# A change to a kernel

A Trainium2 kernel in raw Bass. Each change is traced through the code before it is run; then its result is given, and at the end why.

## The inputs

The reference program's inputs, by name, type and shape:

~~~text
x: float32 [4, 1024, 1024]
ctx_2048: float32 [4, 1024, 1024]
g_xattn: float32 [1]
g_ffn: float32 [1]
L0_xattn_Wq: float32 [1024, 1024]
L0_xattn_bq: float32 [1024]
L0_xattn_Wk: float32 [1024, 1024]
L0_xattn_bk: float32 [1024]
L0_xattn_Wv: float32 [1024, 1024]
L0_xattn_bv: float32 [1024]
L0_xattn_Wo: float32 [1024, 1024]
L0_xattn_bo: float32 [1024]
L0_ffn_w_gate: float32 [1024, 64]
L0_ffn_w_shared_up: float32 [1024, 512]
L0_ffn_w_shared_down: float32 [256, 1024]
L0_ffn_w_up: float32 [64, 1024, 256]
L0_ffn_w_down: float32 [64, 128, 1024]
~~~

## The kernel

This version passes the check below. Parts that the changes do not touch are left out, as marked.

~~~python
from contextlib import ExitStack
import concourse.bass as bass
from concourse import mybir
F32 = mybir.dt.float32
F16 = mybir.dt.float16
BF16 = mybir.dt.bfloat16
I32 = mybir.dt.int32
U32 = mybir.dt.uint32
ALU = mybir.AluOpType
ACT = mybir.ActivationFunctionType
AX_X = mybir.AxisListType.X
P = 128
N = 4096
D = 1024
H = 16
HD = D // H
KC = D // P
EPS = 1e-5
SCALE = 64.0
NEG = -1e30
BLK = 256
NBLK = N // BLK
TOK = P // H
QUAD = 4
PEELED = 3
NQ = BLK // (TOK * QUAD)
NT = N // P
E = 64
TOPK = 6
CAP = 512
TPE = CAP // P
HR = 128
HS = 256
class Step:
    def __init__(self, base, register=None, factor=0):
        self.base, self.register, self.factor = base, register, factor
    def plus(self, n):
        return Step(self.base + n, self.register, self.factor)
    def half(self):
        return Step(self.base // 2, self.register, self.factor // 2)
    def times(self, per, extra=0):
        n = self.base * per + extra
        return max(n, 0) if self.register is None else self.register * (self.factor * per) + n
# ... lines 44 to 49 stand in the diff
    for q, s in enumerate(SLOT):
        for stage, lag in (("weighted", 4), ("turned", 3), ("values", 1), ("scores", 0)):
# ... lines 52 to 58 stand in the diff
            return ctx.enter_context(nc.sbuf_tensor(name, shape, dt))
        def ps(name, shape, dt=F32):
# ... lines 61 to 68 stand in the diff
        xt_hi = sb("xt_hi", [P, KC, BLK], F16)
        xt_lo = sb("xt_lo", [P, KC, BLK], F16)
        ct_hi = sb("ct_hi", [P, KC, BLK], F16)
        ct_lo = sb("ct_lo", [P, KC, BLK], F16)
        qkv = sb("qkv", [P, 2, 3, P, H], F32)
        probs = sb("probs", [P, 2, QUAD, P], F32)
        probs_t = sb("probs_t", [P, 2, QUAD, P], F32)
        values = sb("values", [P, 2, QUAD, HD], F32)
# ... lines 77 to 80 left out
        rstd = sb("rstd", [P, 2], F32)
        power = sb("power", [P, 1], F32)
# ... lines 83 to 90 stand in the diff
        probs_ps = ps("probs_ps", [P, QUAD, P])
# ... lines 92 to 97 stand in the diff
        consts_made = sem("consts_made")
        x_landed = sem("x_landed")
# ... lines 100 to 105 left out
        x_turned = sem("x_turned")
        xt_hi_made = sem("xt_hi_made")
        xt_lo_made = sem("xt_lo_made")
        ct_hi_made = sem("ct_hi_made")
        ct_made = sem("ct_made")
        projected = sem("projected")
# ... lines 112 to 117 stand in the diff
        probs_made = sem("probs_made")
        probs_turned = sem("probs_turned")
        probs_kept = sem("probs_kept")
        values_turned = sem("values_turned")
        values_kept = sem("values_kept")
        attn_made = sem("attn_made")
# ... lines 124 to 129 stand in the diff
            for b in range(1, PEELED):
                step(Step(b), True, True, True)
            with eng.Fori(0, (NBLK - 1 - PEELED) // 2) as j:
                for r in range(2):
                    step(Step(PEELED + r, j, 2), True, True, True)
            step(Step(NBLK - 1), True, True, False)
            step(Step(NBLK), False, True, False)
        with nc.Block() as block:
            @block.sync
            def _(sp):
                sp.dma_start(bias[:], b_qkv).then_inc(bias_landed, 16)
                def load_x(b):
                    sp.wait_ge(x_turned, b.times(2))
                    sp.sem_inc(apart, 1)
                    sp.dma_start(x_in[:], x[bass.ds(b.times(BLK), BLK), :].rearrange("(a p) d -> p a d", p=P)
                                 ).then_inc(x_landed, 16)
                def load_ctx(b):
                    sp.wait_ge(ct_made, b.times(1))
                    sp.sem_inc(apart, 1)
                    sp.dma_start(c_in[:], ctx_t[:, bass.ds(b.times(BLK), BLK)].rearrange("(k p) t -> p k t", p=P)
                                 ).then_inc(c_landed, 16)
                def store(b):
                    sp.wait_ge(attn_kept, b.times(NQ, NQ))
                    sp.sem_inc(apart, 1)
                    par = b.base % 2
                    sp.dma_start(attn_dram[bass.ds(b.times(P), P), :],
# ... lines 156 to 170 stand in the diff
                for par in range(2):
                    sp.wait_ge(attn_stored[par], 16 * NBLK // 2)
# ... lines 173 to 190 stand in the diff
                    pool.tensor_scalar(veps[:, t:t + 1], moments[:, t, 1:2], EPS, None, ALU.add).then_inc(veps_made, 1)
                    pool.wait_ge(veps_made, b.times(2, t + 1))
                    pool.sem_inc(apart, 1)
                    pool.wait_ge(x_normed, b.times(2, t - 1))
                    pool.tensor_tensor(rstd[:, t:t + 1], veps[:, t:t + 1], power[:], ALU.pow).then_inc(rstd_made, 1)
                def split_ctx(b):
                    pool.wait_ge(ct_hi_made, b.times(1, 1))
                    pool.tensor_tensor(ct_lo[:], c_in[:], ct_hi[:], ALU.subtract).then_inc(ct_made, 1)
# ... lines 199 to 204 left out
                def first():
# ... lines 206 to 217 left out
                steps(pool, first, step)
            @block.scalar
            def _(act):
                def split_ctx(b):
# ... lines 222 to 227 stand in the diff
                    act.activation(xt_hi[:, :, t * P:(t + 1) * P], turn_ps[:], ACT.Copy).then_inc(xt_hi_made, 1)
                def keep(b, n):
                    par, part, head = b.base % 2, n // KC, 2 * (n % KC)
                    act.wait_ge(projected, b.times(CHUNKS, n + 1))
                    if n == 0:
                        act.wait_ge(attn_made, b.times(NQ, -NQ))
                    for half in range(2):
                        last = act.activation(qkv[half * HD:(half + 1) * HD, par, part, :, head],
                                              proj_ps[n % 2][0:HD, half * P:(half + 1) * P], ACT.Identity,
                                              bias=bias[0:HD, n:n + 1], scale=1.0 / SCALE)
                    last.then_inc(even_kept, 1)
                def exps(a, q):
                    act.wait_ge(max_made, a.times(NQ, q + 1))
# ... lines 241 to 247 stand in the diff
                def keep_probs(a, q):
                    act.wait_ge(probs_turned, a.times(NQ, q + 1))
# ... lines 250 to 259 stand in the diff
                def step(b, proj, attend, more):
# ... lines 261 to 268 stand in the diff
                                    exps(b.plus(-1), q)
                                if stage == "turned":
                                    keep_probs(b.plus(-1), q)
                        if more and n in TURN:
                            turn(b.plus(1), TURN.index(n))
                steps(act, first, step)
            @block.vector
            def _(dve):
                def moment(b, t):
                    dve.wait_ge(x_landed, b.times(16, 16))
                    for half in range(2):
                        last = dve.bn_stats(stats[:, t, half, :], x_in[:, t, half * 512:(half + 1) * 512])
# ... lines 281 to 289 left out
                def turn(b, t):
                    dve.wait_ge(xt_hi_made, b.times(2, t + 1))
                    dve.tensor_tensor(xt_lo[:, :, t * P:(t + 1) * P], turn_ps[:], xt_hi[:, :, t * P:(t + 1) * P],
                                      ALU.subtract).then_inc(xt_lo_made, 1)
                def keep(b, n):
                    par, part, head = b.base % 2, n // KC, 2 * (n % KC) + 1
                    dve.wait_ge(projected, b.times(CHUNKS, n + 1))
                    if n == 0:
                        dve.wait_ge(attn_made, b.times(NQ, -NQ))
                    for half in range(2):
                        last = dve.tensor_scalar(qkv[half * HD:(half + 1) * HD, par, part, :, head],
# ... lines 301 to 310 stand in the diff
                    dve.wait_ge(probs_made, a.times(NQ, q - 1))
                    dve.reciprocal(rsums[:, q % 2, :], sums[:, q % 2, :]).then_inc(rsum_made, 1)
                def keep_values(a, q):
                    dve.wait_ge(values_turned, a.times(NQ, q + 1))
                    dve.wait_ge(attn_made, a.times(NQ, q - 1))
                    dve.tensor_copy(values[:, q % 2], values_ps).then_inc(values_kept, 1)
                def keep_attn(a, q):
# ... lines 318 to 322 left out
                    for r in range(2):
                        last = dve.tensor_copy(attn[r * HD:(r + 1) * HD, par, half, :, t0:t0 + TOK * QUAD],
                                               got[:, r])
                    last.then_inc(attn_kept, 1)
                def first():
                    for t in range(2):
# ... lines 329 to 346 stand in the diff
                                    inverses(b.plus(-1), q)
# ... lines 348 to 362 left out
            def _(pe):
                def turn(b, t):
                    pe.wait_ge(x_normed, b.times(2, t + 1))
                    pe.wait_ge(xt_lo_made, b.times(2, t))
                    if b.base >= 2:
                        ahead = sum(s + 1 <= TURN[t] for s in SLOT)
                        pe.wait_ge(values_kept, b.plus(-2).times(NQ, ahead))
                    for k in range(KC):
                        last = pe.transpose(turn_ps[:, k, :], x_in[:, t, k * P:(k + 1) * P], ident[:])
                    last.then_inc(x_turned, 1)
                def project(b, n):
                    part, o = n // KC, n % KC
                    if n == 0:
# ... lines 376 to 387 stand in the diff
                    last.then_inc(projected, 1)
                def rows(q):
                    half = q % 2
                    return slice(half * HD, (half + 1) * HD)
                def group(a, part, q, g):
                    t0 = ((q // 2) * QUAD + g) * TOK
                    return qkv[rows(q), a.base % 2, part, t0:t0 + TOK, :].rearrange("d t h -> d (t h)")
                def scores(a, q):
# ... lines 396 to 408 stand in the diff
                    ahead = a.plus(2).times(2, sum(SLOT[q] + 1 > n for n in TURN))
                    pe.wait_ge(xt_lo_made, min(ahead, 2 * NBLK) if isinstance(ahead, int) else ahead)
                    pe.sem_inc(apart, 1)
                    for g in range(QUAD):
                        last = pe.transpose(values_ps[:, g, :], group(a, 2, q, g), ident[rows(q), rows(q)])
                    last.then_inc(values_turned, 1)
                def turn_probs(a, q):
                    pe.wait_ge(probs_made, a.times(NQ, q + 1))
                    pe.wait_ge(probs_kept, a.times(NQ, q))
                    for g in range(QUAD):
                        last = pe.transpose(probs_ps[:, g, :], probs[:, q % 2, g, :], ident[:])
                    last.then_inc(probs_turned, 1)
                def weigh(a, q):
                    pe.wait_ge(probs_kept, a.times(NQ, q + 1))
                    pe.wait_ge(values_kept, a.times(NQ, q + 1))
                    pe.wait_ge(attn_kept, a.times(NQ, q))
                    for g in range(QUAD):
                        last = pe.matmul(attn_ps[:, g, :], values[:, q % 2, g, :], probs_t[:, q % 2, g, :],
# ... lines 427 to 436 stand in the diff
                            project(b, n)
                        if attend:
                            for stage, q in work_after(n):
                                {"scores": scores, "values": turn_values, "turned": turn_probs,
                                 "weighted": weigh}[stage](b.plus(-1), q)
# ... lines 442 to 448 stand in the diff
    with ExitStack() as ctx:
        def sb(name, shape, dt):
            return ctx.enter_context(nc.sbuf_tensor(name, shape, dt))
        def ps(name, shape, dt=F32):
            return ctx.enter_context(nc.psum_tensor(name, shape, dt))
        def sem(name):
# ... lines 455 to 461 stand in the diff
        stage_w = sb("stage_w", [P, 4, D], F32)
        bo_row = sb("bo_row", [P, D], F32)
        x_in = sb("rx_in", [P, 2, D], F32)
        a_in = sb("a_in", [P, 2, KC, P], F32)
        at = pair("at", [P, 2, KC, P])
        y = sb("y", [P, 2, D], F32)
# ... lines 468 to 503 left out
        turn_ps = ps("rturn_ps", [P, KC, P])
        up_ps = ps("up_ps", [P, 2 * HS])
        down_ps = ps("down_ps", [P, D])
# ... lines 507 to 509 left out
        consts_made = sem("consts_made")
        w_landed = [sem(f"w_landed{i}") for i in range(4)]
        w_hi_made = sem("w_hi_made")
        w_lo_made = sem("w_lo_made")
# ... lines 514 to 550 left out
        route_step = sem("route_step")
# ... lines 552 to 559 stand in the diff
        def steps(eng, first, step):
            first()
# ... lines 562 to 570 left out
        with nc.Block() as block:
            @block.sync
            def _(sp):
                def load(t):
                    par = t.base % 2
                    sp.wait_ge(y_made, t.times(1, -1))
                    sp.sem_inc(apart, 1)
                    sp.dma_start(x_in[:, par], x[bass.ds(t.times(P), P), :]).then_inc(x_landed[par], 16)
                    sp.wait_ge(at_lo_made, t.times(1, -1))
                    sp.sem_inc(apart, 1)
                    half = par
                    sp.dma_start(a_in[:, par].rearrange("p k t -> p (k t)"),
# ... lines 583 to 590 stand in the diff
                    sp.wait_ge(empty_made, 2)
                    sp.dma_start(table_dram.rearrange("(p c) o -> p (c o)", p=P),
                                 empty[:].rearrange("p c o -> p (c o)")).then_inc(table_cleared, 16)
                    sp.wait_ge(zeros_made, 1)
                    for i, spare in enumerate((rows_dram, out)):
                        sp.dma_start(spare[N:N + CAP, :].rearrange("(p a) d -> p a d", p=P),
                                     zeros[:].unsqueeze(1).broadcast_to([P, TPE, D])).then_inc(spare_cleared[i], 16)
# ... lines 598 to 834 left out
            def _(pe):
                def three(to, stationary, moving, chunks, these=None):
                    for c in these or range(chunks):
                        pe.matmul(to, stationary(0, c), moving(0, c), start=(c == 0), stop=False)
                        pe.matmul(to, stationary(0, c), moving(1, c), start=False, stop=False)
                        last = pe.matmul(to, stationary(1, c), moving(0, c), start=False, stop=(c == chunks - 1))
                    return last
                def project(t, half, these=None):
                    cols = slice(half * 512, (half + 1) * 512)
                    return three(o_ps[:, cols], lambda i, c: at[i][:, t.base % 2, c, :],
# ... lines 845 to 851 stand in the diff
                        pe.wait_ge(y_made, t.times(1))
                        project(t, 0)
                    if down_it:
# ... lines 855 to 857 left out
                        for c in range(HC):
                            last = pe.transpose(ht_ps[:, c, :], hidden[:, c * P:(c + 1) * P], ident[:])
# ... lines 860 to 902 left out
def expert_phase(nc, persistent, w_up, w_down, rows_dram, table_dram, out):
    ident, apart = persistent["ident"], persistent["apart"]
    with ExitStack() as ctx:
        def sb(name, shape, dt):
            return ctx.enter_context(nc.sbuf_tensor(name, shape, dt))
        def ps(name, shape, dt=F32):
            return ctx.enter_context(nc.psum_tensor(name, shape, dt))
        def sem(name):
            return ctx.enter_context(nc.semaphore("e_" + name))
# ... lines 912 to 915 left out
        rows = sb("rows", [P, 2 * TPE, D], F32)
        WU = KC * 2 * HR
# ... lines 918 to 920 left out
        w_hi = sb("ew_hi", [P, 2, WU + D], F16)
        w_lo = sb("ew_lo", [P, 2, WU + D], F16)
        xt_hi = sb("ext_hi", [P, 2, KC, CAP], F16)
        xt_lo = sb("ext_lo", [P, 2, KC, CAP], F16)
        gsig = sb("egsig", [P, CAP], F32)
        gated = sb("egated", [P, CAP], F32)
        hidden = sb("ehidden", [P, CAP], F32)
        h_hi = sb("h_hi", [P, 2, CAP], F16)
        h_lo = sb("h_lo", [P, 2, CAP], F16)
        outs = sb("outs", [P, TPE, D], F32)
# ... lines 931 to 942 stand in the diff
        turned = sem("turned")
        xt_hi_made = sem("xt_hi_made")
        xt_lo_made = sem("xt_lo_made")
# ... lines 946 to 952 left out
        down_made = sem("down_made")
# ... lines 954 to 959 stand in the diff
            first()
            for e in range(4):
                step(Step(e), True, e >= 1)
            with eng.Fori(0, (E - 6) // 2) as j:
# ... lines 964 to 968 left out
        with nc.Block() as block:
            @block.sync
            def _(sp):
                def load_w(e):
                    par = e.base % 2
                    for part in (UP, DOWN):
                        sp.wait_ge(w_lo_made[part], e.times(1, -1))
                        sp.sem_inc(apart, 1)
                    sp.dma_start(w_in[:, par, 0:WU].rearrange("p (k n) -> p k n", k=KC),
                                 w_up[bass.ds(e.times(D), D), :].rearrange("(k p) n -> p k n", p=P)
                                 ).then_inc(w_landed[UP][par], 16)
                    sp.dma_start(w_in[:, par, WU:WU + D], w_down[bass.ds(e.times(HR), HR), :]
                                 ).then_inc(w_landed[DOWN][par], 16)
                def first():
# ... lines 983 to 988 stand in the diff
                        load_w(e.plus(2))
                steps(sp, first, step)
            @block.gpsimd
# ... lines 992 to 999 stand in the diff
                    pool.wait_ge(index_made, e.times(1, 1))
                    pool.sem_inc(apart, 1)
                    for k in range(TPE):
# ... lines 1003 to 1009 stand in the diff
                    pool.wait_ge(right_kept, e.times(TPE, -TPE))
                    pool.sem_inc(apart, 1)
                    pool.tensor_copy(weight[:, e.base % 2, :], table[:, bass.ds(e.times(TPE), TPE), 1]
                                     ).then_inc(weight_made, 1)
                def add(e):
                    for k in range(TPE):
                        pool.wait_ge(rows_added[k], e.times(16))
                        pool.sem_inc(apart, 1)
# ... lines 1018 to 1044 left out
            def _(act):
                def split_w(e, part):
                    w = (slice(None), e.base % 2, part_cols[part])
                    act.wait_ge(w_landed[part][e.base % 2], e.half().times(16, 16))
                    if part == UP:
                        act.wait_ge(v_made, e.times(1, -1))
                    else:
                        act.wait_ge(down_made, e.times(2 * TPE, -2 * TPE))
                    act.activation(w_hi[w], w_in[w], ACT.Copy, scale=SCALE).then_inc(w_hi_made[part], 1)
                def split_h(e):
                    act.wait_ge(hidden_made, e.times(1, 1))
                    act.wait_ge(down_made, e.times(2 * TPE, -2 * TPE))
                    act.activation(h_hi[:, e.base % 2, :], hidden[:], ACT.Copy).then_inc(h_hi_made, 1)
                def turn(e, k):
# ... lines 1059 to 1065 stand in the diff
                    for k in range(TPE):
                        turn(Step(0), k)
                def step(e, up, down):
                    par = e.base % 2
                    for k in range(TPE):
                        if up and more(e, 1):
# ... lines 1072 to 1074 left out
                        if up and k == 1:
                            act.wait_ge(g_made, e.times(1, 1))
                            act.wait_ge(gated_made, e.times(1))
                            act.activation(gsig[:], g_ps[:], ACT.Sigmoid, scale=1.0 / SCALE).then_inc(gsig_made, 1)
                        if up and k == 2:
                            split_w(e, DOWN)
                    if down:
                        s = e.plus(-1)
                        for k in range(TPE):
                            act.wait_ge(down_made, s.times(2 * TPE, 2 * k + 1))
# ... lines 1085 to 1091 stand in the diff
                                split_h(e)
                    elif up:
                        split_h(e)
                steps(act, first, step)
            @block.vector
            def _(dve):
                def split_w(e, part):
                    w = (slice(None), e.base % 2, part_cols[part])
                    dve.wait_ge(w_hi_made[part], e.times(1, 1))
                    dve.scalar_tensor_tensor(w_lo[w], w_in[w], SCALE, w_hi[w], ALU.mult, ALU.subtract
                                             ).then_inc(w_lo_made[part], 1)
# ... lines 1103 to 1109 stand in the diff
                    dve.wait_ge(gated_made, e.times(1, 1))
                    dve.wait_ge(h_lo_made, e.times(1))
                    dve.tensor_tensor(hidden[:], gated[:], v_ps[:], ALU.mult).then_inc(hidden_made, 1)
                def split_h(e):
                    dve.wait_ge(h_hi_made, e.times(1, 1))
                    dve.tensor_tensor(h_lo[:, e.base % 2, :], hidden[:], h_hi[:, e.base % 2, :], ALU.subtract
                                      ).then_inc(h_lo_made, 1)
                def first():
# ... lines 1118 to 1120 left out
                def step(e, up, down):
                    par = e.base % 2
                    for k in range(TPE):
# ... lines 1124 to 1127 left out
                        if up and k == 2:
                            dve.wait_ge(gsig_made, e.times(1, 1))
                            dve.scalar_tensor_tensor(gated[:], g_ps[:], 1.0 / SCALE ** 2, gsig[:],
                                                     ALU.mult, ALU.mult).then_inc(gated_made, 1)
# ... lines 1132 to 1134 left out
                    if down:
                        s = e.plus(-1)
                        for k in range(TPE):
                            dve.wait_ge(down_made, s.times(2 * TPE, 2 * k + 2))
# ... lines 1139 to 1145 stand in the diff
                                split_h(e)
                    elif up:
                        split_h(e)
                steps(dve, first, step)
            @block.tensor
# ... lines 1151 to 1161 stand in the diff
                    out = (g_ps, v_ps)[part][:]
                    for c in range(half * KC // 2, (half + 1) * KC // 2):
                        at = c * 2 * HR + part * HR
                        wh, wl = (w[:, par, at:at + HR] for w in (w_hi, w_lo))
                        pe.matmul(out, wh, xt_hi[:, par, c, :], start=(c == 0), stop=False)
                        pe.matmul(out, wh, xt_lo[:, par, c, :], start=False, stop=False)
                        last = pe.matmul(out, wl, xt_hi[:, par, c, :], start=False, stop=(c == KC - 1))
                    if half == 1:
                        last.then_inc((g_made, v_made)[part], 1)
                def down_tile(s, k):
                    par = s.base % 2
# ... lines 1173 to 1182 stand in the diff
                        turn(Step(0), k)
                def step(e, up, down):
                    if up:
                        pe.wait_ge(w_lo_made[UP], e.times(1, 1))
                        pe.wait_ge(xt_lo_made, e.times(TPE, TPE))
# ... lines 1188 to 1200 left out
def gated_cross_attention_and_moe(nc, x, ctx_t, w_qkv, b_qkv, w_o, b_o, gains, w_gate, w_shared_up,
                                  w_shared_down, w_up, w_down, out):
    attn_dram = nc.dram_tensor("attn_dram", [NBLK * P, KC * BLK], F32, kind="Internal").ap()
    rows_dram = nc.dram_tensor("rows_dram", [N + CAP, D], F32, kind="Internal").ap()
    table_dram = nc.dram_tensor("table_dram", [E * CAP, 2], F32, kind="Internal").ap()
    with ExitStack() as ctx:
        def sb(name, shape, dt):
            return ctx.enter_context(nc.sbuf_tensor(name, shape, dt))
        persistent = {
            "ident": sb("ident", [P, P], F32),
            "gates": sb("gates", [P, 4], F32),
        }
        ident, gates = persistent["ident"], persistent["gates"]
        persistent["apart"] = apart = ctx.enter_context(nc.semaphore("apart"))
# ... lines 1215 to 1217 left out
        with nc.Block() as block:
            @block.sync
            def _(sp):
                sp.dma_start(gates[:, 2:4], gains.to_broadcast([P, 2])).then_inc(gains_landed, 16)
            @block.scalar
            def _(act):
# ... lines 1224 to 1226 left out
                act.activation(gates[:, 2:4], gates[:, 0:2], ACT.Copy, scale=1.0 / SCALE).then_inc(tanh_made, 1)
            @block.gpsimd
            def _(pool):
                pool.memset(ident[:], 0.0).then_inc(cleared, 1)
# ... lines 1231 to 1239 stand in the diff
    import concourse.bacc as bacc
    from concourse.bass_utils import run_bass_kernel_spmd
# ... lines 1242 to 1266 left out
~~~

## The check

Each version is built for the chip and then run in the instruction-level simulator with its race detector on. The run must end, and the outputs must be finite and agree with the reference within bounds. A version can fail by a data race, a semaphore race, a deadlock, NaN or inf, wrong values, a read of memory that it has not written, or a refusal by the build. The simulator fills memory that was never written with NaN and refuses most reads of bytes that still belong to an earlier tile.

## Change 1, to the kernel above

~~~diff
--- before.py
+++ after.py
@@ -44,6 +44,7 @@
 CHUNKS = 3 * KC
 SLOT = [0, 2, 5, 8, 10, 13, 16, 18]
 TURN = [12, 18]
+WO_SPLIT = 10
 STATS = [3, 4]
 def work_after(n):
     found = []
@@ -52,7 +53,7 @@
             if s + lag == n:
                 found.append((stage, q))
     return sorted(found, key=lambda f: f[1])
-def attention_phase(nc, persistent, x, ctx_t, w_qkv, b_qkv, attn_dram):
+def attention_phase(nc, persistent, wq_wo, x, ctx_t, w_qkv, b_qkv, w_o, attn_dram):
     ident, apart = persistent["ident"], persistent["apart"]
     with ExitStack() as ctx:
         def sb(name, shape, dt):
@@ -61,8 +62,10 @@
             return ctx.enter_context(nc.psum_tensor(name, shape, dt))
         def sem(name):
             return ctx.enter_context(nc.semaphore(name))
-        w_hi = sb("w_hi", [P, 3, KC, D], F16)
-        w_lo = sb("w_lo", [P, 3, KC, D], F16)
+        wk_wv = [sb(f"wk_wv_{part}", [P, 2, KC, D], F16) for part in ("hi", "lo")]
+        def weights(i):
+            return [wq_wo[i][:], wk_wv[i][:, 0], wk_wv[i][:, 1]]
+        w_hi, w_lo = weights(0), weights(1)
         bias = sb("bias", [P, 3 * KC], F32)
         x_in = sb("x_in", [P, 2, D], F32)
         c_in = sb("c_in", [P, KC, BLK], F32)
@@ -83,8 +86,8 @@
         neg_max = sb("neg_max", [P, 2, QUAD], F32)
         sums = sb("sums", [P, 2, QUAD], F32)
         rsums = sb("rsums", [P, 2, QUAD], F32)
-        own = sb("own", [TOK, P], BF16)
-        others = sb("others", [TOK, QUAD * P], BF16)
+        masked = sb("masked", [P, 2, QUAD, P], F32)
+        mask = sb("mask", [P, P], F32)
         turn_ps = ps("turn_ps", [P, KC, P])
         proj_ps = [ps(f"proj_ps{i}", [P, 512]) for i in range(2)]
         score_ps = [ps(f"score_ps{i}", [P, QUAD, P]) for i in range(2)]
@@ -92,6 +95,9 @@
         attn_ps = ps("attn_ps", [HD, QUAD, P])
         values_ps = turn_ps[:, 0:2, :].rearrange("p k (c d) -> p (k c) d", d=HD)
         w_landed = [sem(f"w_landed{i}") for i in range(4)]
+        wo_landed = [sem(f"wo_landed{i}") for i in range(4)]
+        wo_hi_made = sem("wo_hi_made")
+        wo_lo_made = sem("wo_lo_made")
         w_hi_made = sem("w_hi_made")
         w_lo_made = sem("w_lo_made")
         bias_landed = sem("bias_landed")
@@ -112,6 +118,7 @@
         even_kept = sem("even_kept")
         odd_kept = sem("odd_kept")
         scored = sem("scored")
+        masked_made = sem("masked_made")
         max_made = sem("max_made")
         exp_made = sem("exp_made")
         rsum_made = sem("rsum_made")
@@ -124,6 +131,8 @@
         attn_kept = sem("attn_kept")
         attn_stored = [sem(f"attn_stored{i}") for i in range(2)]
         stage_w = attn[:, :, :, :, :].rearrange("p a b k t -> p (a b) (k t)")
+        stage_wo = [x_in[:, i] for i in range(2)] + [
+            c_in[:, i * 4:(i + 1) * 4, :].rearrange("p k t -> p (k t)") for i in range(2)]
         def steps(eng, first, step):
             first()
             step(Step(0), True, False, True)
@@ -156,15 +165,26 @@
                                  attn[:, par].rearrange("p a k t -> p (a k t)")).then_inc(attn_stored[par], 16)
                 def first():
                     load_x(Step(0))
-                    load_ctx(Step(0))
                     for m in range(CHUNKS):
                         sp.wait_ge(w_lo_made, max(m - 3, 0))
-                        sp.sem_inc(apart, 1)
                         sp.dma_start(stage_w[:, m % 4, :], w_qkv[m * P:(m + 1) * P, :]).then_inc(w_landed[m % 4], 16)
+                        if m == KC - 1:
+                            load_ctx(Step(0))
+                        if m == CHUNKS // 2:
+                            load_x(Step(1))
+                def load_wo():
+                    sp.wait_ge(x_turned, 2 * NBLK)
+                    sp.wait_ge(ct_made, NBLK)
+                    for m in range(KC):
+                        sp.wait_ge(wo_lo_made, max(m - 3, 0))
+                        sp.dma_start(stage_wo[m % 4], w_o[m * P:(m + 1) * P, :]).then_inc(wo_landed[m % 4], 16)
                 def step(b, proj, attend, more):
                     if more:
-                        load_x(b.plus(1))
+                        if attend:
+                            load_x(b.plus(1))
                         load_ctx(b.plus(1))
+                    elif proj:
+                        load_wo()
                     if attend:
                         store(b.plus(-1))
                 steps(sp, first, step)
@@ -173,18 +193,14 @@
             @block.gpsimd
             def _(pool):
                 pool.memset(power[:], -0.5).then_inc(consts_made, 1)
-                pool.memset(own[:], 0.0).then_inc(consts_made, 1)
-                pool.memset(others[:], NEG).then_inc(consts_made, 1)
+                pool.memset(mask[:], 0.0).then_inc(consts_made, 1)
+                pool.wait_ge(consts_made, 2)
+                by_token = mask[:].rearrange("p (t h) -> p t h", h=H)
+                pool.affine_select(out=by_token, in_=by_token, compare_op=ALU.is_ge, fill=NEG, base=0,
+                                   pattern=[[-H, TOK], [0, H]], channel_multiplier=1).then_inc(consts_made, 1)
                 pool.wait_ge(consts_made, 3)
-                pool.affine_select(out=own[:].rearrange("k (t h) -> k t h", h=H),
-                                   in_=own[:].rearrange("k (t h) -> k t h", h=H),
-                                   compare_op=ALU.not_equal, fill=1.0, base=0,
-                                   pattern=[[-1, TOK], [0, H]], channel_multiplier=1).then_inc(consts_made, 1)
-                pool.affine_select(out=others[:].rearrange("k (g t h) -> k g t h", g=QUAD, h=H),
-                                   in_=others[:].rearrange("k (g t h) -> k g t h", g=QUAD, h=H),
-                                   compare_op=ALU.not_equal, fill=0.0, base=0,
-                                   pattern=[[0, QUAD], [-1, TOK], [0, H]],
-                                   channel_multiplier=1).then_inc(consts_made, 1)
+                pool.affine_select(out=by_token, in_=by_token, compare_op=ALU.is_ge, fill=NEG, base=H - 1,
+                                   pattern=[[H, TOK], [0, H]], channel_multiplier=-1).then_inc(consts_made, 1)
                 def deviation(b, t):
                     pool.wait_ge(moments_made, b.times(2, t + 1))
                     pool.sem_inc(apart, 1)
@@ -222,6 +238,14 @@
                     act.wait_ge(c_landed, b.times(16, 16))
                     act.wait_ge(projected, b.times(CHUNKS))
                     act.activation(ct_hi[:], c_in[:], ACT.Copy).then_inc(ct_hi_made, 1)
+                def split_w(m):
+                    act.wait_ge(w_landed[m % 4], 16 * (m // 4 + 1))
+                    act.activation(w_hi[m // KC][:, m % KC, :], stage_w[:, m % 4, :], ACT.Copy, scale=SCALE
+                                   ).then_inc(w_hi_made, 1)
+                def split_wo(m):
+                    act.wait_ge(projected, (NBLK - 1) * CHUNKS + KC)
+                    act.wait_ge(wo_landed[m % 4], 16 * (m // 4 + 1))
+                    act.activation(wq_wo[0][:, m, :], stage_wo[m % 4], ACT.Copy, scale=SCALE).then_inc(wo_hi_made, 1)
                 def turn(b, t):
                     act.wait_ge(x_turned, b.times(2, t + 1))
                     act.wait_ge(projected, b.times(CHUNKS, KC - CHUNKS))
@@ -241,7 +265,7 @@
                     act.wait_ge(probs_turned, a.times(NQ, q - 1))
                     act.wait_ge(rsum_made, a.times(NQ, q - 1))
                     for g in range(QUAD):
-                        last = act.activation(probs[:, q % 2, g, :], score_ps[q % 2][:, g, :], ACT.Exp,
+                        last = act.activation(probs[:, q % 2, g, :], masked[:, q % 2, g, :], ACT.Exp,
                                               bias=neg_max[:, q % 2, g:g + 1],
                                               accum_out=sums[:, q % 2, g:g + 1])
                     last.then_inc(exp_made, 1)
@@ -250,10 +274,8 @@
                     act.wait_ge(attn_made, a.times(NQ, q - 1))
                     act.activation(probs_t[:, q % 2], probs_ps[:], ACT.Copy).then_inc(probs_kept, 1)
                 def first():
-                    for m in range(CHUNKS):
-                        act.wait_ge(w_landed[m % 4], 16 * (m // 4 + 1))
-                        act.activation(w_hi[:, m // KC, m % KC, :], stage_w[:, m % 4, :], ACT.Copy, scale=SCALE
-                                       ).then_inc(w_hi_made, 1)
+                    for m in range(KC):
+                        split_w(m)
                     for t in range(2):
                         turn(Step(0), t)
                     act.wait_ge(bias_landed, 16)
@@ -261,8 +283,13 @@
                     if proj:
                         split_ctx(b)
                     for n in range(CHUNKS):
+                        if proj and not attend and n < KC:
+                            for m in (KC + 2 * n, KC + 2 * n + 1):
+                                split_w(m)
                         if proj:
                             keep(b, n)
+                        if proj and not more and 0 <= n - WO_SPLIT < KC:
+                            split_wo(n - WO_SPLIT)
                         if attend:
                             for stage, q in work_after(n):
                                 if stage == "scores":
@@ -301,10 +328,23 @@
                                                  proj_ps[n % 2][HD:P, half * P:(half + 1) * P],
                                                  1.0 / SCALE, bias[HD:P, n:n + 1], ALU.mult, ALU.add)
                     last.then_inc(odd_kept, 1)
+                def split_w(m):
+                    dve.wait_ge(w_hi_made, m + 1)
+                    dve.scalar_tensor_tensor(w_lo[m // KC][:, m % KC, :], stage_w[:, m % 4, :], SCALE,
+                                             w_hi[m // KC][:, m % KC, :], ALU.mult, ALU.subtract
+                                             ).then_inc(w_lo_made, 1)
+                def split_wo(m):
+                    dve.wait_ge(wo_hi_made, m + 1)
+                    dve.scalar_tensor_tensor(wq_wo[1][:, m, :], stage_wo[m % 4], SCALE, wq_wo[0][:, m, :],
+                                             ALU.mult, ALU.subtract).then_inc(wo_lo_made, 1)
                 def maxima(a, q):
                     dve.wait_ge(scored, a.times(NQ, q + 1))
                     dve.wait_ge(exp_made, a.times(NQ, q - 1))
-                    dve.tensor_reduce(neg_max[:, q % 2, :], score_ps[q % 2][:], AX_X, ALU.max, negate=True
+                    dve.tensor_tensor(masked[:, q % 2], score_ps[q % 2][:],
+                                      mask[:].unsqueeze(1).broadcast_to([P, QUAD, P]), ALU.add
+                                      ).then_inc(masked_made, 1)
+                    dve.wait_ge(masked_made, a.times(NQ, q + 1))
+                    dve.tensor_reduce(neg_max[:, q % 2, :], masked[:, q % 2], AX_X, ALU.max, negate=True
                                       ).then_inc(max_made, 1)
                 def inverses(a, q):
                     dve.wait_ge(exp_made, a.times(NQ, q + 1))
@@ -329,18 +369,21 @@
                         moment(Step(0), t)
                     for t in range(2):
                         norm(Step(0), t)
-                    for m in range(CHUNKS):
-                        dve.wait_ge(w_hi_made, m + 1)
-                        dve.scalar_tensor_tensor(w_lo[:, m // KC, m % KC, :], stage_w[:, m % 4, :], SCALE,
-                                                 w_hi[:, m // KC, m % KC, :], ALU.mult, ALU.subtract
-                                                 ).then_inc(w_lo_made, 1)
+                    for m in range(KC):
+                        split_w(m)
                     for t in range(2):
                         turn(Step(0), t)
                     dve.wait_ge(bias_landed, 16)
+                    dve.wait_ge(consts_made, 4)
                 def step(b, proj, attend, more):
                     for n in range(CHUNKS):
+                        if proj and not attend and n < KC:
+                            for m in (KC + 2 * n, KC + 2 * n + 1):
+                                split_w(m)
                         if proj:
                             keep(b, n)
+                        if proj and not more and 0 <= n - WO_SPLIT < KC:
+                            split_wo(n - WO_SPLIT)
                         if attend:
                             for stage, q in work_after(n - 1):
                                 if stage == "scores":
@@ -376,12 +419,14 @@
                         pe.wait_ge(xt_lo_made, b.times(2, 2))
                     if n == KC:
                         pe.wait_ge(ct_made, b.times(1, 1))
+                    if o == 0 and b.register is None and b.base == 0:
+                        pe.wait_ge(w_lo_made, n + KC)
                     pe.wait_ge(even_kept, b.times(CHUNKS, n - 1))
                     pe.wait_ge(odd_kept, b.times(CHUNKS, n - 1))
                     hi, lo = (xt_hi, xt_lo) if part == 0 else (ct_hi, ct_lo)
                     out = proj_ps[n % 2][:, 0:BLK]
                     for k in range(KC):
-                        wh, wl = (w[:, part, k, o * P:(o + 1) * P] for w in (w_hi, w_lo))
+                        wh, wl = (w[part][:, k, o * P:(o + 1) * P] for w in (w_hi, w_lo))
                         pe.matmul(out, wh, hi[:, k, :], start=(k == 0), stop=False)
                         pe.matmul(out, wh, lo[:, k, :], start=False, stop=False)
                         last = pe.matmul(out, wl, hi[:, k, :], start=False, stop=(k == KC - 1))
@@ -396,13 +441,10 @@
                     if q == 0:
                         pe.wait_ge(even_kept, a.times(CHUNKS, CHUNKS))
                         pe.wait_ge(odd_kept, a.times(CHUNKS, CHUNKS))
-                    pe.wait_ge(exp_made, a.times(NQ, q - 1))
-                    out = score_ps[q % 2]
-                    pe.matmul(out[:].rearrange("p g c -> p (g c)"), own[:], others[:], start=True, stop=False,
-                              skip_group_check=True)
+                    pe.wait_ge(masked_made, a.times(NQ, q - 1))
                     for g in range(QUAD):
-                        last = pe.matmul(out[:, g, :], group(a, 0, q, g), group(a, 1, q, g), start=False, stop=True,
-                                         skip_group_check=True)
+                        last = pe.matmul(score_ps[q % 2][:, g, :], group(a, 0, q, g), group(a, 1, q, g),
+                                         start=True, stop=True)
                     last.then_inc(scored, 1)
                 def turn_values(a, q):
                     pe.wait_ge(values_kept, a.times(NQ, q))
@@ -427,10 +469,8 @@
                                          start=True, stop=True)
                     last.then_inc(attn_made, 1)
                 def first():
-                    pe.wait_ge(consts_made, 5)
                     for t in range(2):
                         turn(Step(0), t)
-                    pe.wait_ge(w_lo_made, CHUNKS)
                 def step(b, proj, attend, more):
                     for n in range(CHUNKS):
                         if proj:
@@ -442,7 +482,7 @@
                         if more and n in TURN:
                             turn(b.plus(1), TURN.index(n))
                 steps(pe, first, step)
-def routing_phase(nc, persistent, x, w_o, b_o, w_gate, w_shared_up, w_shared_down, attn_dram, rows_dram,
+def routing_phase(nc, persistent, wo, x, b_o, w_gate, w_shared_up, w_shared_down, attn_dram, rows_dram,
                   table_dram, out):
     ident, gates, apart = persistent["ident"], persistent["gates"], persistent["apart"]
     HC = HS // P
@@ -455,7 +495,6 @@
             return ctx.enter_context(nc.semaphore("r_" + name))
         def pair(name, shape):
             return sb(name + "_hi", shape, F16), sb(name + "_lo", shape, F16)
-        wo = pair("wo", [P, KC, D])
         wg = pair("wg", [P, KC, E])
         up = pair("up", [P, KC, 2 * HS])
         down = pair("down", [P, HC, D])
@@ -552,8 +591,7 @@
         entry_made = sem("entry_made")
         scattered = [sem(f"scattered{i}") for i in range(2)]
         tokens_made = sem("tokens_made")
-        jobs = [(w_o[k * P:(k + 1) * P, :], D, wo[0][:, k, :], wo[1][:, k, :]) for k in range(KC)]
-        jobs += [(w_gate[k * P:(k + 1) * P, :], E, wg[0][:, k, :], wg[1][:, k, :]) for k in range(KC)]
+        jobs = [(w_gate[k * P:(k + 1) * P, :], E, wg[0][:, k, :], wg[1][:, k, :]) for k in range(KC)]
         jobs += [(w_shared_up[k * P:(k + 1) * P, :], 2 * HS, up[0][:, k, :], up[1][:, k, :]) for k in range(KC)]
         jobs += [(w_shared_down[k * P:(k + 1) * P, :], D, down[0][:, k, :], down[1][:, k, :]) for k in range(HC)]
         CHAIN = 14
@@ -583,8 +621,8 @@
                                  attn_dram[bass.ds(t.plus(-half).times(P // 2), P), half * D:(half + 1) * D]
                                  ).then_inc(a_landed[par], 16)
                 def first():
+                    load(Step(0))
                     sp.dma_start(bo_row[:], b_o.to_broadcast([P, D])).then_inc(row_landed, 16)
-                    load(Step(0))
                     for m, (source, width, _, _) in enumerate(jobs):
                         sp.wait_ge(w_lo_made, max(m - 3, 0))
                         sp.dma_start(stage_w[:, m % 4, 0:width], source).then_inc(w_landed[m % 4], 16)
@@ -845,7 +883,6 @@
                                  lambda i, c: wo[i][:, c, cols], KC, these)
                 def first():
                     pe.wait_ge(consts_made, 6)
-                    pe.wait_ge(w_lo_made, KC)
                 def step(t, project_it, up_it, down_it):
                     if project_it:
                         pe.wait_ge(at_lo_made, t.times(1, 1))
@@ -931,12 +968,13 @@
         turn_ps = ps("eturn_ps", [P, KC, P])
         g_ps = ps("g_ps", [P, CAP])
         v_ps = ps("v_ps", [P, CAP])
-        down_ps = [[ps(f"edown_ps{i}{j}", [P, 512]) for j in range(2)] for i in range(2)]
+        down_ps = [ps(f"edown_ps{i}", [P, D]) for i in range(2)]
+        spare_turn_ps = down_ps[1][:].rearrange("p (k t) -> p k t", k=KC)
         table_landed = sem("table_landed")
         index_made = sem("index_made")
         target_made = sem("target_made")
         weight_made = sem("weight_made")
-        gathered = [sem(f"gathered{i}") for i in range(2)]
+        gathered = [[sem(f"gathered{i}_{k}") for k in range(TPE)] for i in range(2)]
         w_landed = [[sem(f"w_landed{part}{i}") for i in range(2)] for part in (UP, DOWN)]
         w_hi_made = [sem(f"w_hi_made{part}") for part in (UP, DOWN)]
         w_lo_made = [sem(f"w_lo_made{part}") for part in (UP, DOWN)]
@@ -954,6 +992,8 @@
         left_kept = sem("left_kept")
         right_kept = sem("right_kept")
         rows_added = [sem(f"rows_added{k}") for k in range(TPE)]
+        def turned_ps(e, k):
+            return spare_turn_ps if e.register is None and e.base == 0 and k % 2 else turn_ps[:]
         def more(e, ahead):
             return not (isinstance(e.times(1), int) and e.base + ahead >= E)
         def steps(eng, first, step):
@@ -983,6 +1023,8 @@
                     sp.dma_start(table[:].rearrange("p c o -> p (c o)"),
                                  table_dram.rearrange("(p c) o -> p (c o)", p=P)).then_inc(table_landed, 16)
                     load_w(Step(0))
+                    for k in range(TPE):
+                        sp.wait_ge(gathered[0][k], 16)
                     load_w(Step(1))
                 def step(e, up, down):
                     if more(e, 2):
@@ -992,8 +1034,9 @@
             def _(pool):
                 def gather(e):
                     par = e.base % 2
-                    pool.wait_ge(gathered[par], e.half().times(16 * TPE))
-                    pool.sem_inc(apart, 1)
+                    for k in range(TPE):
+                        pool.wait_ge(gathered[par][k], e.half().times(16))
+                        pool.sem_inc(apart, 1)
                     pool.wait_ge(turned, e.times(TPE, -TPE))
                     pool.sem_inc(apart, 1)
                     pool.tensor_copy(index[:, par, :], table[:, bass.ds(e.times(TPE), TPE), 0]).then_inc(index_made, 1)
@@ -1003,7 +1046,7 @@
                         pool.indirect_dma_start(
                             out=rows[:, par * TPE + k, :], out_offset=None, in_=rows_dram,
                             in_offset=bass.IndirectOffsetOnAxis(ap=index[:, par, k:k + 1], axis=0),
-                            bounds_check=N + CAP - 1, oob_is_err=True).then_inc(gathered[par], 16)
+                            bounds_check=N + CAP - 1, oob_is_err=True).then_inc(gathered[par][k], 16)
                 def weights(e):
                     pool.wait_ge(left_kept, e.times(TPE, -TPE))
                     pool.sem_inc(apart, 1)
@@ -1059,7 +1102,7 @@
                     act.wait_ge(turned, e.times(TPE, k + 1))
                     if k == 0:
                         act.wait_ge(v_made, e.times(1, -1))
-                    act.activation(xt_hi[:, e.base % 2, :, k * P:(k + 1) * P], turn_ps[:], ACT.Copy
+                    act.activation(xt_hi[:, e.base % 2, :, k * P:(k + 1) * P], turned_ps(e, k), ACT.Copy
                                    ).then_inc(xt_hi_made, 1)
                 def first():
                     split_w(Step(0), UP)
@@ -1085,7 +1128,7 @@
                             if k == 0:
                                 act.wait_ge(weight_made, s.times(1, 1))
                             act.wait_ge(rows_added[k], s.times(16))
-                            act.activation(outs[:, k, 0:512], down_ps[k % 2][0][:], ACT.Copy,
+                            act.activation(outs[:, k, 0:512], down_ps[k % 2][:, 0:512], ACT.Copy,
                                            scale=weight[:, s.base % 2, k:k + 1]
                                            ).then_inc(left_kept, 1)
                             if up and k == 0:
@@ -1103,7 +1146,7 @@
                 def turn(e, k):
                     dve.wait_ge(xt_hi_made, e.times(TPE, k + 1))
                     cols = slice(k * P, (k + 1) * P)
-                    dve.tensor_tensor(xt_lo[:, e.base % 2, :, cols], turn_ps[:], xt_hi[:, e.base % 2, :, cols],
+                    dve.tensor_tensor(xt_lo[:, e.base % 2, :, cols], turned_ps(e, k), xt_hi[:, e.base % 2, :, cols],
                                       ALU.subtract).then_inc(xt_lo_made, 1)
                 def multiply(e):
                     dve.wait_ge(v_made, e.times(1, 1))
@@ -1139,7 +1182,7 @@
                             if k == 0:
                                 dve.wait_ge(weight_made, s.times(1, 1))
                             dve.wait_ge(rows_added[k], s.times(16))
-                            dve.tensor_scalar(outs[:, k, 512:D], down_ps[k % 2][1][:],
+                            dve.tensor_scalar(outs[:, k, 512:D], down_ps[k % 2][:, 512:D],
                                               weight[:, s.base % 2, k:k + 1], None, ALU.mult
                                               ).then_inc(right_kept, 1)
                             if up and k == 1:
@@ -1151,11 +1194,11 @@
             def _(pe):
                 def turn(e, k):
                     par = e.base % 2
-                    if k == 0:
-                        pe.wait_ge(gathered[par], e.half().times(16 * TPE, 16 * TPE))
-                    pe.wait_ge(xt_lo_made, e.times(TPE, k))
+                    pe.wait_ge(gathered[par][k], e.half().times(16, 16))
+                    first = e.register is None and e.base == 0
+                    pe.wait_ge(xt_lo_made, max(k - 1, 0) if first else e.times(TPE, k))
                     for c in range(KC):
-                        last = pe.transpose(turn_ps[:, c, :], rows[:, par * TPE + k, c * P:(c + 1) * P], ident[:])
+                        last = pe.transpose(turned_ps(e, k)[:, c, :], rows[:, par * TPE + k, c * P:(c + 1) * P], ident[:])
                     last.then_inc(turned, 1)
                 def up_half(e, part, half):
                     par = e.base % 2
@@ -1173,10 +1216,11 @@
                     for half, kept in ((0, left_kept), (1, right_kept)):
                         pe.wait_ge(kept, s.times(TPE, k - 1))
                         cols = slice(WU + half * 512, WU + (half + 1) * 512)
+                        to = down_ps[k % 2][:, half * 512:(half + 1) * 512]
                         hh, hl = (h[:, par, k * P:(k + 1) * P] for h in (h_hi, h_lo))
-                        pe.matmul(down_ps[k % 2][half][:], hh, w_hi[:, par, cols], start=True, stop=False)
-                        pe.matmul(down_ps[k % 2][half][:], hh, w_lo[:, par, cols], start=False, stop=False)
-                        pe.matmul(down_ps[k % 2][half][:], hl, w_hi[:, par, cols], start=False, stop=True
+                        pe.matmul(to, hh, w_hi[:, par, cols], start=True, stop=False)
+                        pe.matmul(to, hh, w_lo[:, par, cols], start=False, stop=False)
+                        pe.matmul(to, hl, w_hi[:, par, cols], start=False, stop=True
                                   ).then_inc(down_made, 1)
                 def first():
                     for k in range(TPE):
@@ -1231,9 +1275,12 @@
                 pool.wait_ge(cleared, 1)
                 pool.affine_select(out=ident[:], in_=ident[:], compare_op=ALU.not_equal, fill=1.0, base=0,
                                    pattern=[[-1, P]], channel_multiplier=1)
-        attention_phase(nc, persistent, x, ctx_t, w_qkv, b_qkv, attn_dram)
-        routing_phase(nc, persistent, x, w_o, b_o, w_gate, w_shared_up, w_shared_down, attn_dram, rows_dram,
-                      table_dram, out)
+        with ExitStack() as until_routed:
+            wq_wo = [until_routed.enter_context(nc.sbuf_tensor(f"wq_wo_{part}", [P, KC, D], F16))
+                     for part in ("hi", "lo")]
+            attention_phase(nc, persistent, wq_wo, x, ctx_t, w_qkv, b_qkv, w_o, attn_dram)
+            routing_phase(nc, persistent, wq_wo, x, b_o, w_gate, w_shared_up, w_shared_down, attn_dram, rows_dram,
+                          table_dram, out)
         expert_phase(nc, persistent, w_up, w_down, rows_dram, table_dram, out)
 def kernel(**inputs):
     import numpy as np
~~~

### Trace

1. Hunks in order.
- `WO_SPLIT`, signatures: w_o moves to the attention phase.
- Weights: `wq_wo` pair (outer scope) plus `wk_wv` replace `w_hi`/`w_lo`.
- `own`/`others` become `masked` [P,2,4,128] and `mask` [P,128], F32. New semaphores: `wo_landed`, `wo_hi_made`, `wo_lo_made`, `masked_made`. `stage_wo` aliases `x_in` and `c_in`.
- SP: `load_ctx(0)` at m=7, `load_x(1)` at m=12, `load_wo` in step 15.
- Pool: mask made by two selects. ACT/DVE: weight splits moved into step 0, w_o splits into step 15. DVE adds the mask. PE: new w_lo waits, plain score matmuls.
- Routing: 8 jobs fewer, `load(Step(0))` earlier, one PE wait gone.
- Expert: `down_ps` becomes two 2-bank tensors, a spare transpose target, per-tile `gathered`, SP waits before `load_w(Step(1))`.

2. SBUF in attention, bytes per partition. Weights 98304; x_in, c_in 16384; xt and ct pairs 16384; qkv 49152; probs, probs_t, values 10240; attn 16384 (2 x 2048 floats, from its store); masked and mask 4608. That is 211456. With ident 512, bias 96, the printed small tensors and an estimate for the unseen stats, moments and veps, each rounded to 32 bytes, it comes to about 212450. The Trainium skill gives 224 KiB less a 16 KiB scratch, 212992 bytes. It fits by a few hundred bytes; four declarations (lines 77 to 80) are unseen, attn presumably among them, so a little risk remains.

3. PSUM. Attention is unchanged at 2+2+2+1+1 = 8 banks. Expert: turn 2, g 1, v 1, down 2x2 = 8. Each 512-column half of `down_ps` is one whole bank, so ACT (0:512) and DVE (512:D) stay in different banks.

4. Can the weight start-up deadlock? SP for m=8..11 needs w_lo_made 5..8, all made by DVE's `first`. m=12 needs 9. ACT in step 0 first runs `split_ctx`, needing c_landed 16, and `load_ctx(0)` was issued after m=7. At n=0 ACT splits 8 and 9, and `split_w(8)` waits w_landed[0] >= 48, the third load there. DVE then makes 9, so SP issues m=12. `load_x(1)` waits x_turned 2, done in PE's `first`. m=23 waits 20, met at n=5. All loads get through.

5. Does PE read weights too early? `pe.wait_ge(w_lo_made, n + KC)` at n=0, 8, 16 asks 8, 16, 24. DVE reaches 16 at n=3 and 24 at n=7, needing only projections n<=6. ACT and DVE splits precede keep(n), and PE at n needs kept n-1; no cycle. The removed `CHUNKS` wait is replaced part by part.

6. x loads: with attend false, step 0 skips `load_x(1)`, which `first` already did; step 1 loads 2, and step 14 loads 15. DVE's `moment(1)` in step 0 needs the m=12 point, freed at n=0. The count of 16 loads is intact.

7. Is stage_w (attn) free when keep_attn begins? The last DVE split is step 0, n=7; PE waits `w_lo_made` 24 at n=16 of that step, and DVE's `keep` waits for that projection before keep_attn starts in step 1. ACT's reads precede w_hi_made, which DVE waited on.

8. `load_wo` overwrites x_in and c_in. x_turned 32 covers block 15's transposes, which follow the norm. ct_made 16 follows Pool's read of c_in, itself after ct_hi. Those are the last readers. Slots: x_in[:,0], x_in[:,1], and two c_in halves of 4x256 = 1024 columns. m=4 waits wo_lo_made 1, so each slot has one load in flight.

9. Does w_o overwrite w_q under PE? `projected >= 15*24+8 = 368` follows project(15,7), the last part-0 read, and matmuls complete in program order. DVE's low half waits wo_hi_made after it. Splits run at n=10..17. SP holds store(14) behind `load_wo`; keep_attn(14) needs only the store of block 12, already issued in step 13. m=7 needs wo_lo_made 4, made by DVE at n=13, ahead of ACT's n=17. No ring forms.

10. Mask. First select keeps p-16t >= 0, second keeps 15-p+16t >= 0; together t = p//16, else NEG. For p=17: t<=1 and t>=1. consts_made runs 1,2, wait 2, 3, wait 3, 4; DVE waits 4 before its first maxima. PE's lost `consts_made` wait covered own/others only; ident comes from the earlier block, and PE's first transpose also waits x_normed, downstream of Pool's rstd.

11. Scores. score_ps[q%2] is now read only by DVE's add. PE waits masked_made q-1, so tile q-2 was read. masked[q%2] is rewritten after exp_made q-1, when ACT finished tile q-2. The reduction waits masked_made q+1 on its own engine, as the skill requires for same-engine read-after-write. The add has one PSUM input, and its mask is a broadcast from SBUF. ACT waits max_made q+1 before reading masked. Each group's start clears the bank's written bits, harmless because every group is a single matmul and data stay. Masked entries become about -1e30 and exp gives 0; finite.

12. Routing. wo is written in the previous block and read by `wo[i][:, c, cols]`. Waits on w_lo_made in lines 598 to 834 and 860 to 902 are left out; 18 jobs remain, and a literal count above 18 there would hang, but no printed line shows one.

13. Expert start. turn(0,k): k=0 turn_ps, k=1 spare, k=2 waits xt_lo_made 1, k=3 waits 2. So k=2 overwrites after tile 0's subtraction, k=3 after tile 1's. ACT and DVE use the same `turned_ps`. While PE writes one pair of banks, readers of the other are elsewhere. Expert 1's tile 0 waits 4. down_tile(0,1) comes after xt_lo_made 4, so the spare's reads are over.

14. `gathered[par][k]`: for e=2 Pool waits 16 and PE 32; e=0 waits 0 and 16. One gather per semaphore is in flight. SP's wait for 16 is met by the first gather in full, and that needs only table_landed, whose DMA SP issued before. No circle.

15. Nothing printed breaks. The riskiest access is w_o landing in w_q's place, closed by `act.wait_ge(projected, (NBLK - 1) * CHUNKS + KC)`. What remains is the narrow SBUF margin and unseen routing counts. The forecast is a pass.

Verdict before the run: it passes the check (chance of passing: 79 in 100).

### Result

The version passed the check.

## Why change 1 passed

A near version deadlocked:

~~~text
DeadlockException: Deadlock detected!
simulate(): machine quiescent with 8 timeline(s) still parked — deadlock:
  The program has branches, so an instruction said to be still to come may never run.
  Core 0: PE is stuck at I-3267 (EventSemaphore, just before kernel.py:411): consts_made (Sem117) is 4 and must be >= 5. Everything found on this core that adds to it has run; PL I-272 (TensorScalarAffineSelect, kernel.py:199) is the last in program order.
[cut]
~~~

From that version to this one:

~~~diff
--- before.py
+++ after.py
@@ -171,4 +171,6 @@
                         if m == KC - 1:
                             load_ctx(Step(0))
+                        if m == CHUNKS // 2:
+                            load_x(Step(1))
                 def load_wo():
                     sp.wait_ge(x_turned, 2 * NBLK)
@@ -179,5 +181,6 @@
                 def step(b, proj, attend, more):
                     if more:
-                        load_x(b.plus(1))
+                        if attend:
+                            load_x(b.plus(1))
                         load_ctx(b.plus(1))
                     elif proj:
@@ -467,8 +470,6 @@
                     last.then_inc(attn_made, 1)
                 def first():
-                    pe.wait_ge(consts_made, 5)
                     for t in range(2):
                         turn(Step(0), t)
-                    pe.wait_ge(w_lo_made, CHUNKS)
                 def step(b, proj, attend, more):
                     for n in range(CHUNKS):
~~~

The easiest place to break is PE's entry into the phase, because this change affects both waits in its `first`: the total of `consts_made` falls, and most increments of `w_lo_made` move into step 0.

`consts_made` now gets four increments: two memsets (`power`, `mask`) and two `affine_select` calls. The passing kernel had five, so `pe.wait_ge(consts_made, 5)` was met there. The near version kept that wait, and its message says so: PE is stuck with `consts_made` at 4 needing 5, and the last adder, I-272, has run. The rule, that a wait above the total of all increments is never met, follows from the code and the message.

This version drops the wait. PE no longer reads constants made by those increments, and DVE, which reads `mask`, asks for the real total: `dve.wait_ge(consts_made, 4)`.

The near version also kept `pe.wait_ge(w_lo_made, CHUNKS)`. By the code it would hang too (not run): DVE reaches 8 in `first` and 10 at n = 0, then `keep(0)` waits for a projection that PE, waiting for 24, has not issued. Here `pe.wait_ge(w_lo_made, n + KC)` asks 8, 16 and 24 at n = 0, 8 and 16, while DVE reaches 16 at n = 3 and 24 at n = 7.

On a chip. No chip run of this version is shown, and a pass in the simulator leaves that open.

The trace in hindsight. The forecast was right. Step 10 decided it by counting `consts_made` to 4 and matching DVE's wait; step 5 closed the companion risk, the per-part weight wait. 

Step 2 rested on an estimate for tensors whose declarations are left out, about 212450 bytes against about 208 KiB; the build accepted the version, which settles that it fits. Step 12 rested on left-out waits on `w_lo_made` with 18 jobs; the completed run shows that none hangs. Step 9's `keep_attn` wait, step 10's link from x_normed to rstd and step 14's first gather also lean partly on left-out lines.

Step 15 named w_o replacing w_q as the riskiest access; the near run shows that PE's entry wait on `consts_made` was a risk too.

To carry over. When a change removes producers of a counted semaphore or moves them behind the consumer's own work, recount the increments and recheck every wait on it, including one on an engine that no longer uses the data.
